# A change to a kernel

A Trainium2 kernel in raw Bass. Each change is traced through the code before it is run; then its result is given, and at the end why.

## The inputs

From the reference program:

~~~python
kernel_name = 'mk_vit_tower_d1_tok_img256_94b556'
~~~

The reference program's inputs, by name, type and shape:

~~~text
x: float32 [8, 3, 512, 512]
L0_tok_Wp: float32 [768, 256]
L0_tok_bp: float32 [256]
L0_tok_W1: float32 [2, 256]
L0_tok_b1: float32 [256]
L0_tok_W2: float32 [256, 256]
L0_tok_b2: float32 [256]
L0_attn_ln_gamma: float32 [256]
L0_attn_ln_beta: float32 [256]
L0_attn_W_qkv: float32 [768, 256]
L0_attn_W_gate: float32 [256, 256]
L0_attn_b_gate: float32 [256]
L0_attn_W_final: float32 [256, 256]
L0_attn_b_final: float32 [256]
L0_ffn_W1: float32 [256, 1024]
L0_ffn_b1: float32 [1024]
L0_ffn_Wg: float32 [1024, 8]
L0_ffn_bg: float32 [8]
L0_ffn_Wd: float32 [8, 1024, 256]
L0_ffn_bd: float32 [8, 256]
~~~

## The kernel

This version passes the check below. Parts that the changes do not touch are left out, as marked.

~~~python
from contextlib import ExitStack
import concourse.bass as bass
from concourse import mybir
F32 = mybir.dt.float32
F32R = mybir.dt.float32r
I32 = mybir.dt.int32
ALU = mybir.AluOpType
ACT = mybir.ActivationFunctionType
AX_X = mybir.AxisListType.X
P = 128
IMAGES = 8
TOKENS = 1024
TILES = TOKENS // P
ALL_TILES = IMAGES * TILES
D = 256
DC = D // P
KC = 3 * 16 * 16 // P
HALF = TOKENS // 2
HEADS, HD = 8, 32
GROUPS = HEADS // 4
STEPS = HEADS * TILES
HID = 1024
HC = HID // P
EXPERTS = 8
SLOTS = ALL_TILES + EXPERTS
ROW = HID + D + 4
PROB = HID + D
USED = SLOTS - 1
GUARD = 4
RING = 6
# ... lines 31 to 37 stand in the diff
SR = 2
O_BANK, SPARE = 4, 6
EPS = 1e-5
SCALE = float(HD) ** -0.5
def vit_layer_kernel(nc, x, w_patch, pos_in, pos_w1, pos_w2, pos_bias, ln_gamma, ln_beta, w_qk, w_v,
                     w_gate, b_gate, w_final, b_final, w_ffn1, b_ffn1, w_router, b_router, w_down,
                     b_down, identity, pick_in, upper, rank, slot_start, column, token_id, out):
    token_rows = nc.dram_tensor("token_rows", (ALL_TILES * P, ROW), F32).ap()
    table = nc.dram_tensor("slot_table", (SLOTS - ALL_TILES + EXPERTS * ALL_TILES, P), F32).ap()
    table_flat = table.rearrange("s (p o) -> (s p) o", o=1)
    block_view = token_rows.rearrange("(b h j r) d -> b h r j d", b=IMAGES, h=2, r=BLK)
    rows_view = token_rows.rearrange("(b t p) d -> b p t d", b=IMAGES, t=TILES)
    out_rows = out.rearrange("b t d -> (b t) d")
    with ExitStack() as ctx:
        def sem(name):
            return ctx.enter_context(nc.semaphore(name))
        def tensor(stack, name, shape, dt=F32):
            return stack.enter_context(nc.sbuf_tensor(name, shape, dt))
        ps = ctx.enter_context(nc.psum_tensor("ps", [P, 8, 512], F32))
        ident = tensor(ctx, "ident", [P, P])
        wf1 = tensor(ctx, "wf1", [P, 2, DC, HID], F32R)
        bf1 = tensor(ctx, "bf1", [P, HC])
        ones = tensor(ctx, "ones", [P, P], F32R)
        up = tensor(ctx, "up", [P, P])
        rnk = tensor(ctx, "rnk", [P, EXPERTS])
        brt = tensor(ctx, "brt", [P, EXPERTS])
        sst = tensor(ctx, "sst", [P, SLOTS])
        tid = tensor(ctx, "tid", [P, ALL_TILES])
        rl = tensor(ctx, "rl", [P, TILES, EXPERTS])
        ee = tensor(ctx, "ee", [P, TILES, EXPERTS])
        pos = tensor(ctx, "pos", [P, TILES, EXPERTS])
        oh = tensor(ctx, "oh", [P, GUARD + TILES + 1, EXPERTS])
        oh_half = tensor(ctx, "oh_half", [P, 2, GUARD + TILES // 2 + 1, EXPERTS])
        run = tensor(ctx, "run", [P, 3, GUARD + TILES + 1, EXPERTS])
        red = tensor(ctx, "red", [P, 4, TILES])
        prob = tensor(ctx, "prob", [P, TILES, ROW - PROB])
        addr_f = tensor(ctx, "addr_f", [P, TILES])
        addr_i = tensor(ctx, "addr_i", [P, TILES], I32)
        base = tensor(ctx, "base", [P, 2, EXPERTS])
        part = tensor(ctx, "part", [P, 3])
        sa = ExitStack()
# ... lines 79 to 96 stand in the diff
        turned = ExitStack()
        nt = tensor(turned, "nt", [P, DC, TOKENS])
        pr = tensor(turned, "pr", [P, PR, TOKENS])
        turned.close()
        rear = ExitStack()
        nt_high = tensor(rear, "nt_high", [P, DC, TOKENS], F32R)
        nt_low = tensor(rear, "nt_low", [P, DC, TOKENS], F32R)
        staged_b = tensor(rear, "staged_b", [P, CB, 4, BLK])
        ht = tensor(rear, "ht", [P, HC, HALF])
        rear.close()
        over = ExitStack()
        over_rear = tensor(over, "over_rear", [P, 5, 2 * TOKENS])
        wr = tensor(over, "wr", [P, HC, 32])
        vecs = tensor(over, "vecs", [P, 3, DC])
        gamma, beta, bgate = vecs[:, 0, :], vecs[:, 1, :], vecs[:, 2, :]
        hbgate = tensor(over, "hbgate", [P, DC])
        pick = tensor(over, "pick", [P, EXPERTS])
        bst = tensor(over, "bst", [P, 3, TILES, 6])
        mv = tensor(over, "mv", [P, 3, TILES, 2])
        rstd = tensor(over, "rstd", [P, 3, TILES])
        vare = tensor(over, "vare", [P, 3, TILES])
        half_neg = tensor(over, "half_neg", [P, 2, TILES])
        nmax = tensor(over, "nmax", [P, 16])
# ... lines 120 to 125 stand in the diff
        staged = (staged_b, staged_a)
        posin = pr[0:3, 0, :]
# ... lines 128 to 134 stand in the diff
        tab = rows[0:SLOTS, RING - 1, 0:P]
        slot_from = tensor(sc, "slot_from", [P, SLOTS], I32)
        slot_to = tensor(sc, "slot_to", [P, SLOTS], I32)
        slot_expert = tensor(sc, "slot_expert", [P, SLOTS], I32)
        slot_f = tensor(sc, "slot_f", [P, 2, SLOTS])
        cnt_i = tensor(sc, "cnt_i", [P, 2, EXPERTS], I32)
        cnt = tensor(sc, "cnt", [P, 7, EXPERTS])
        row_i = tensor(sc, "row_i", [P, 1], I32)
        place_i = tensor(sc, "place_i", [P, 2, TILES // 2], I32)
        place_f = tensor(sc, "place_f", [P, 3, TILES // 2])
        row_hot = rows[:, RING - 2, 0:TILES // 2 * P].rearrange("p (t n) -> p t n", t=TILES // 2)
# ... lines 146 to 160 stand in the diff
            S[name] = sem(name)
        def both(name):
            return S[name + "0"], S[name + "1"]
        x_in = both("x_in")
        stacked = [[S[f"stack{g}{hh}"] for hh in range(4)] for g in range(GROUPS)]
        qk_parts = qk[:].rearrange("p w a t -> p (w a) t")
        STACK = ((0, 3, 2), (1, 3, 1), (0, 4, 3))
# ... lines 168 to 182 stand in the diff
                eng.wait_ge(S[name] if isinstance(name, str) else name, value)
        def hold(eng, name, value):
            if not isinstance(value, int):
                value = eng.to_reg(value)
                eng.wait_ge(S["setup"], 1)
# ... lines 188 to 196 left out
        EMBED_AT = {8 + m: divmod(m, 3) for m in range(24)}
# ... lines 198 to 208 left out
        WEIGH_AT = {k: [(i, j) for i in range(15) if i != 7 for j in range(4)
                        if k == min(4 * i + 5 + j // 2 * 2, (i // TILES + 1) * G_STEPS - 1)] for k in range(STEPS)}
        assert max(EMBED_AT) < G_STEPS and max(LOW0_AT) < STEPS
        block = ctx.enter_context(nc.Block())
        @block.sync
        def _(sp):
            for dst, src in ((posin, pos_in), (posw1, pos_w1)):
                sp.dma_start(dst, src).then_inc(S["pos_in0"], 16)
            for t in range(2):
                sp.dma_start(xt[:, t], x[0, t]).then_inc(x_in[t], 16)
            for t in range(2, TILES):
                sp.dma_start(x_first[:, t - 2], x[0, t]).then_inc(S[f"x_first{t // 2 - 1}"], 16)
            for dst, src in ((vecs[:, 0, :], ln_gamma), (vecs[:, 1, :], ln_beta), (vecs[:, 2, :], b_gate),
                             (ident[:], identity), (wqk[:], w_qk), (wv[:], w_v), (wg[:], w_gate)):
                sp.dma_start(dst, src).then_inc(S["early"], 16)
            for dst, src in ((bfin[:], b_final), (wf1_in, w_ffn1), (wfin[:], w_final), (bf1[:], b_ffn1),
                             (wr[:], w_router), (pick[:], pick_in), (up[:], upper), (rnk[:], rank), (brt[:], b_router),
                             (sst[:], slot_start), (tid[:], token_id)):
                sp.dma_start(dst, src).then_inc(S["consts"], 16)
            def load_tile(b, t):
                sp.dma_start(xt[:, t % 2], x[b, t]).then_inc(x_in[t % 2], 16)
            def load_rest(b):
                for t in range(2, TILES):
                    hold(sp, "emb_mm", b * TILES + t - 1)
                    load_tile(b, t)
            def store_hidden(b, u):
                hf, kg = u // 2, u % 2
                hold(sp, "hu_done", b * 16 + 4 * u + 4)
                for i in range(P // BLK):
                    at_col = kg * HALF + i * P
                    sp.dma_start(block_view[b, hf, :, :, at_col:at_col + P],
                                 staged[kg][i * BLK:(i + 1) * BLK].rearrange("r j k c -> r j (k c)")
                                 ).then_inc(row_out[kg], 16)
            def load_stack(b, g):
                hold(sp, "qk_lo", b * 8 + 4 * (g + 1))
                hold(sp, "score_mm", b * STEPS + g * G_STEPS)
                for hh in range(4):
                    src = slice(32 * hh, 32 * hh + 32)
                    for r, (first, end, step) in enumerate(STACK):
                        sp.dma_start(st[32 * r:32 * r + 32, :, hh, :].bitcast(F32),
                                     qk_parts[src, first:end:step, :].bitcast(F32)).then_inc(stacked[g][hh], 16)
            def store_prob(b):
# ... lines 251 to 261 stand in the diff
                    for t in range(2):
                        hold(sp, "emb_mm", b * TILES + 7 + t)
                        load_tile(b + 1, t)
                    load_rest(b + 1)
                load_stack(b, 1)
# ... lines 267 to 287 stand in the diff
            sp.wait_ge(S["ff_mm"], 16 * IMAGES)
            sp.dma_start(bd[:], b_down[None, :, :].broadcast_to([P, EXPERTS, D])).then_inc(S["bd_in"], 16)
            for i in range(2):
                sp.wait_ge(y_out[i], 16 * ((USED + 1 - i) // 2))
        @block.gpsimd
        def _(pool):
            nc.gpsimd.memset(half_neg[:], -0.5).then_inc(S["pow_ready"], 1)
            pool.wait_ge(S["pow_ready"], 1)
            def root_1(b):
                hold(pool, "var1", b + 1)
                nc.gpsimd.tensor_scalar(vare[:, 0], mv[:, 0, :, 1], EPS, None, ALU.add).then_inc(S["eps1"], 1)
                nc.gpsimd.tensor_scalar(vare[:, 1], mv[:, 0, :, 1], 1.0 + EPS, EPS * EPS, ALU.mult, ALU.add
                                        ).then_inc(S["eps1"], 1)
                wait(pool, "eps1", 2 * b + 2)
                nc.gpsimd.tensor_tensor(rstd[:, 0:2], vare[:, 0:2], half_neg[:], ALU.pow).then_inc(S["rstd1"], 1)
            def root_3(b):
                hold(pool, "var3", b + 1)
                nc.gpsimd.tensor_scalar(vare[:, 2], mv[:, 2, :, 1], EPS, None, ALU.add).then_inc(S["eps3"], 1)
                wait(pool, "eps3", b + 1)
# ... lines 307 to 313 stand in the diff
                nc.gpsimd.tensor_tensor(h, h, bfin[:, None, :].broadcast_to([P, TILES, D]), ALU.add
# ... lines 315 to 321 stand in the diff
            pool.wait_ge(S["zeroed"], 1)
            nc.gpsimd.dma_start(rows_zero, zero).then_inc(S["table_in"], 16)
            def place(b, unit, tiles):
                wait(pool, "table_in", 16)
                wait(pool, "addr_ready", unit + 1)
                for t in tiles:
                    nc.gpsimd.indirect_dma_start(
                        table_flat, bass.IndirectOffsetOnAxis(addr_i[:, t:t + 1], 0),
                        tid[:, b * TILES + t:b * TILES + t + 1], None,
# ... lines 331 to 337 stand in the diff
            def image(b, par, before, after):
                if before:
                    root_3(b - 1)
                if before:
                    store_rear(b - 1, 1 - par)
                if after:
                    front(b + 1, 1 - par)
# ... lines 345 to 356 stand in the diff
            pool.wait_ge(S["lg_done"], 2 * IMAGES)
            for i in range(STAGED):
                pool.wait_ge(row_out[i], 16 * IMAGES * 8)
            pool.wait_ge(S["table_out"], 16 * (ALL_TILES - TILES // 2))
            nc.gpsimd.indirect_dma_start(tab, None, table, bass.IndirectOffsetOnAxis(row_i[0:SLOTS, 0:1], 0)
                                         ).then_inc(S["tab_in"], 16)
            pool.wait_ge(S["slots_in"], 1)
            pool.wait_ge(S["h_out"], 16 * IMAGES)
            pool.wait_ge(S["prob_out"], 16 * IMAGES)
            def gather_rows(s):
                if s >= RING:
                    pool.wait_ge(y_out[s % 2], 16 * ((s - RING) // 2 + 1))
                nc.gpsimd.indirect_dma_start(
                    rows[:, s % RING, :], None, token_rows,
                    bass.IndirectOffsetOnAxis(slot_from[:, s:s + 1], 0)).then_inc(row_in[s % RING], 16)
            def scatter_rows(s):
                pool.wait_ge(S["y_ready"], s + 1)
                nc.gpsimd.indirect_dma_start(
                    out_rows, bass.IndirectOffsetOnAxis(slot_to[:, s:s + 1], 0), rows[:, s % RING, HID:PROB], None,
# ... lines 376 to 383 left out
        def _(pe):
            mm = nc.tensor.matmul
            def spare(j):
                return ps[:, SPARE + j % 2, :]
            def position(t):
                o = ps[:, 4 + t // 2, (t % 2) * D:(t % 2 + 1) * D]
                for c in range(DC):
                    last = mm(o, posr[:, c, t * P:(t + 1) * P], posw2[:, c, :], start=(c == 0), stop=(c == DC - 1),
                              skip_group_check=True)
                last.then_inc(S["pos_mm2"], 1)
            def first_embed(t):
# ... lines 395 to 398 left out
                source = xt[:, t] if t < 2 else x_first[:, t - 2]
                for k in range(KC):
                    last = mm(ps[:, t // 2, (t % 2) * D:(t % 2 + 1) * D], source[:, k, :], wp[:, k, :],
                              start=(k == 0), stop=(k == KC - 1), skip_group_check=True)
                last.then_inc(S["emb_mm"], 1)
            pe.wait_ge(S["pos_in0"], 16 * 2)
            for c in range(DC):
                for hf in range(2):
                    mm(ps[:, 4 + 2 * c + hf, :], posw1[:, c * P:(c + 1) * P], posin[:, hf * HALF:(hf + 1) * HALF],
# ... lines 408 to 417 left out
            def embed(b, t, part):
                if part == 0:
                    wait(pe, x_in[t % 2], b * 64 - 32 + 16 * (t // 2))
                    if t >= 2:
                        wait(pe, "emb_h", b * TILES + t - 1)
                for k in range(2 * part, 2 * part + 2):
                    last = mm(spare(t)[:, 0:D], xt[:, t % 2, k, :], wp[:, k, :], start=(k == 0), stop=(k == KC - 1))
                if part == 2:
                    last.then_inc(S["emb_mm"], 1)
            def turn(b, j):
                hf, w = j // 4, j % 4
                wait(pe, ("n_ready", "a_ready")[w // 2], b + 1)
# ... lines 430 to 435 left out
                last.then_inc(S["tr_mm"], 1)
            def project(b, g, j, c):
# ... lines 438 to 440 left out
                last = mm(spare(j), wqk[:, c, w * D + g * P:w * D + (g + 1) * P],
                          nt[:, c, hf * HALF:(hf + 1) * HALF], start=(c == 0), stop=(c == DC - 1))
                if c == DC - 1:
                    last.then_inc(S["qk_mm"], 1)
            def score(b, k):
                g, i, hh = k // G_STEPS, (k % G_STEPS) // 4, k % 4
                if k % G_STEPS < 4:
                    wait(pe, stacked[g][hh], (b + 1) * 3 * 16)
                if k >= SR:
                    wait(pe, "exp_done", b * STEPS + k - SR + 1)
                for j in range(2):
                    last = mm(ps[:, 2 * (k % SR) + j, :], stq[:, hh, i * P:(i + 1) * P],
                              stk[:, hh, j * 512:(j + 1) * 512], start=True, stop=True)
                last.then_inc(S["score_mm"], 1)
            def weigh(b, gi, j):
                i = gi % TILES
                if j == 0:
                    wait(pe, "vs_ready", b * 16 + gi + 1)
                    if i == 0:
                        wait(pe, "og_ready", b * 4 + 2 * (gi // TILES))
                for hh in range(4):
                    last = mm(ps[32 * hh:32 * hh + 32, O_BANK + j // 2, (j % 2) * D:(j % 2 + 1) * D], vs[:, gi % 2, hh, :],
                              pr[:, (4 * gi + hh) % PR, j * D:(j + 1) * D],
                              start=(i == 0 and j % 2 == 0), stop=(i == TILES - 1), skip_group_check=True)
                if j == 3:
                    last.then_inc(S["pv_mm"], 1)
            def values(b, g, h):
# ... lines 468 to 476 left out
                last.then_inc(S["v_mm"], 1)
            def gates(b, c2, hf, c):
                last = mm(spare(hf), wg[:, c, c2 * P:(c2 + 1) * P],
                          at[:, c, hf * HALF:(hf + 1) * HALF], start=(c == 0), stop=(c == DC - 1))
                if c == DC - 1:
                    last.then_inc(S["g_mm"], 1)
# ... lines 483 to 497 left out
            def norm_turn(b, exps):
                for j in range(4):
                    hf, c = j // 2, j % 2
                    if c == 0:
                        wait(pe, "xn_ready", 2 * b + hf + 1)
# ... lines 503 to 522 left out
            def turn_logits(b, hf, bank):
# ... lines 524 to 527 left out
                last.then_inc(S["lg2_mm"], 1)
            def router(b):
# ... lines 530 to 538 left out
                for k in range(1, HC):
                    if k == 2:
                        wait(pe, "lg_done", b * 2 + 1)
# ... lines 542 to 546 left out
            def prefix(unit, o):
# ... lines 548 to 552 left out
                mm(o[:, 0:count * EXPERTS], ones[:].bitcast(F32),
                   sums[:, GUARD:GUARD + count].rearrange("p t e -> p (t e)"), start=False, stop=True).then_inc(S["r_mm"], 1)
            def front_start(b):
# ... lines 556 to 559 left out
                for j in range(4):
                    for c in range(DC):
# ... lines 562 to 567 left out
            def image(b, par, before, after):
# ... lines 569 to 575 left out
                for j in range(2):
# ... lines 577 to 580 left out
                    for c in range(DC):
                        gates(b, 0, j, c)
                for k in range(STEPS):
                    if k == G_STEPS:
                        if after:
                            wait(pe, "emb_h", (b + 1) * TILES + TILES)
                        else:
                            wait(pe, "qk_lo", b * 8 + 8)
                        if before:
                            norm_turn(b - 1, b * STEPS + G_STEPS)
# ... lines 591 to 604 left out
                    if after and k in EMBED_AT:
                        t, part = EMBED_AT[k]
                        if t < 2 and part == 0:
                            wait(pe, "qk_lo", b * 8 + 7 + t)
                        embed(b + 1, t, part)
                    if k in GATE_AT:
                        hf, c = GATE_AT[k]
                        if before and hf == 0 and c == 0:
                            wait(pe, "lg_done", b * 2)
                        gates(b, 1, hf, c)
                    if after and k in TURN_AT:
# ... lines 616 to 618 left out
                    if before and k == PREFIX_AT:
                        if after:
# ... lines 621 to 624 left out
                    if after and k in QK0_AT:
# ... lines 626 to 631 left out
                    if after and k in VALUE_AT:
# ... lines 633 to 640 left out
            norm_turn(IMAGES - 1, IMAGES * STEPS)
# ... lines 642 to 646 left out
            mm(ps[:, 2, 0:SLOTS], tab, ident[0:SLOTS, 0:SLOTS], start=True, stop=False)
            pe.wait_ge(S["hot_ready"], 1)
            for t in range(TILES // 2):
                last = mm(ps[:, 2, 0:SLOTS], row_hot[:, t, :], slot_hot[:, t, :], start=False, stop=(t == TILES // 2 - 1))
# ... lines 651 to 662 left out
            def expert_rows(s):
                wait(pe, "y_ready", s - 1)
                e = pe.value_load(slot_expert[0:1, s:s + 1], min_val=0, max_val=EXPERTS - 1)
                o = ps[:, 4 + s % 2, 0:D]
                for k in range(HC):
# ... lines 668 to 674 stand in the diff
            pe.wait_ge(S["wd_low"], WD_PIECES)
            for s in range(USED):
                if s + 1 < USED:
                    turn_rows(s + 1)
                expert_rows(s)
        @block.scalar
        def _(act):
            actv = nc.scalar.activation
# ... lines 683 to 686 left out
            nc.scalar.dma_start(posbias, pos_bias[None, :, :].broadcast_to([P, 2, D])).then_inc(S["pos_in1"], 16)
            for j in range(4):
                act.wait_ge(S["pos_mm"], j + 1)
                actv(posr[:, j // 2, (j % 2) * HALF:(j % 2 + 1) * HALF], ps[:, 4 + j, :], ACT.Relu).then_inc(S["pos_relu"], 1)
            act.wait_ge(S["early"], 16 * N_EARLY)
            def turned(b, j):
                hf, w = j // 4, j % 4
                wait(act, "tr_mm", b * 8 + j + 1)
                if w < 2:
                    actv(nt[:, w, hf * HALF:(hf + 1) * HALF], spare(j), ACT.Identity,
                         bias=beta[:, w:w + 1], scale=gamma[:, w:w + 1]).then_inc(S["tr_read"], 1)
                else:
                    actv(at[:, w - 2, hf * HALF:(hf + 1) * HALF], spare(j), ACT.Identity).then_inc(S["tr_read"], 1)
            def high(b, g, j):
                hf, w = j // 2, j % 2
                wait(act, "qk_mm", b * 8 + 4 * g + j + 1)
                if j == 0:
                    for hh in range(4):
                        if g == 0:
                            wait(act, stacked[1][hh], b * 3 * 16)
                        else:
                            wait(act, stacked[0][hh], (b + 1) * 3 * 16)
                actv(qk[:, w, 0, hf * HALF:(hf + 1) * HALF], spare(j), ACT.Identity,
                     scale=(SCALE if w == 0 else 1.0)).then_inc(S["qk_hi"], 1)
            def gated_tanh(b, c, hf):
                wait(act, "g_mm", b * 4 + 2 * c + hf + 1)
                actv(gate[:, c, hf * HALF:(hf + 1) * HALF], spare(hf), ACT.Tanh,
                     bias=hbgate[:, c:c + 1], scale=0.5).then_inc(S["g_tanh"], 1)
            def valued(b, g, h):
                wait(act, "v_mm", b * 4 + 2 * g + h + 1)
                wait(act, "vs_ready", b * 16 - 8 * (1 - g))
                actv(v[:, 4 * h:4 * h + 4, g * P:(g + 1) * P], spare(h).rearrange("p (t d) -> p t d", t=4), ACT.Identity,
# ... lines 719 to 738 stand in the diff
                    actv(nt_high[:, j % 2, (j // 2) * HALF:(j // 2 + 1) * HALF], ps[:, j, :], ACT.Identity).then_inc(S["xt_high"], 1)
                for hf in range(2):
                    for k in range(HC):
                        bank = 1 if hf == 1 and k == 0 else k
                        wait(act, "ff_mm", b * 16 + 8 * hf + k + 1)
                        if hf == 1:
# ... lines 745 to 752 stand in the diff
            for j in range(8):
                turned(0, j)
            for j in range(4):
                high(0, 0, j)
            for h in range(2):
                valued(0, 0, h)
            act.wait_ge(S["consts"], 16 * N_CONSTS)
            actv(wf1[:, 0], wf1_in, ACT.Identity).then_inc(S["wf1_high"], 1)
            def image(b, par, before, after):
# ... lines 762 to 769 left out
                for k in range(STEPS):
                    if k == G_STEPS and before:
                        router(b - 1)
                    wait(act, "max_done", b * STEPS + k + 1)
                    if before and k == G_STEPS + 2:
                        wait(act, "lg2_mm", b * 2)
# ... lines 776 to 780 left out
                    if k >= PR:
                        wait(act, "pv_mm", b * 16 + (k - PR) // 4 + 1)
                    actv(pr[:, k % PR, :], ps[:, 2 * (k % SR):2 * (k % SR) + 2, :].rearrange("p a n -> p (a n)"),
                         ACT.Exp, bias=nmax[:, k % 16:k % 16 + 1], accum_out=rsum[:, k % 16:k % 16 + 1]
                         ).then_inc(S["exp_done"], 1)
                    if after and k in TURN_AT:
# ... lines 787 to 791 left out
                    if k in QK1_AT and QK1_AT[k][1] == 1:
                        high(b, 1, QK1_AT[k][0])
                    if after and k in QK0_AT and QK0_AT[k][1] == 1:
                        high(b + 1, 0, QK0_AT[k][0])
# ... lines 796 to 805 stand in the diff
                for c in range(2):
                    wait(act, "gt_mm", 2 * s + c + 1)
                    if c == 0:
                        wait(act, "y_mm", s - 1)
                    actv(hg[:, s % 2, 0, 4 * c:4 * c + 4, :].rearrange("p k n -> p (k n)"),
                         ps[:, 2 * (s % 2) + c, :], ACT.Identity).then_inc(S["hg_high"], 1)
        @block.vector
        def _(dve):
# ... lines 814 to 818 left out
            V.tensor_tensor(posbias[:, 0], posbias[:, 0], posbias[:, 1], ALU.add).then_inc(S["pos_sum"], 1)
# ... lines 820 to 824 left out
            def stats(src, b, ln):
                for t in range(TILES):
                    last = V.bn_stats(bst[:, ln - 1, t, :], src[:, t, :])
                last.then_inc(S[f"stats{ln}"], 1)
                aggregate(b, ln)
            def aggregate(b, ln):
                hold(dve, f"stats{ln}", b + 1)
                for t in range(TILES):
                    last = V.bn_aggr(mv[:, ln - 1, t, :], bst[:, ln - 1, t, :])
                last.then_inc(S[f"var{ln}"], 1)
            def normalise(dst, src, b, ln, done):
                hold(dve, "rstd1", b + 1)
                for t in range(TILES):
                    last = V.tensor_scalar(dst[:, t, :], src[:, t, :], mv[:, 0, t, 0:1], rstd[:, ln - 1, t:t + 1],
                                           ALU.subtract, ALU.mult)
                last.then_inc(S[done], 1)
            def embedded(b, par, t):
                wait(dve, "emb_mm", b * TILES + (t + 1 if b else t // 2 * 2 + 2))
# ... lines 843 to 857 stand in the diff
                V.scalar_tensor_tensor(
                    qk[:, w, 1, hf * HALF:(hf + 1) * HALF], spare(j), SCALE if w == 0 else 1.0,
                    qk[:, w, 0, hf * HALF:(hf + 1) * HALF].bitcast(F32), ALU.mult, ALU.subtract
                ).then_inc(S["qk_lo"], 1)
            def scale_v(b, gi):
                g, i = gi // TILES, gi % TILES
                col = (4 * gi) % 16
                wait(dve, "exp_done", b * STEPS + 4 * gi + 4)
                V.reciprocal(rinv[:, gi % 2, :], rsum[:, col:col + 4]).then_inc(S["rinv_done"], 1)
                wait(dve, "rinv_done", b * 16 + gi + 1)
                wait(dve, "pv_mm", b * 16 + gi - 1)
                V.tensor_tensor(vs[:, gi % 2], v[:, i, g * P:(g + 1) * P].rearrange("p (a d) -> p a d", a=4),
                                rinv[:, gi % 2, :, None].broadcast_to([P, 4, HD]), ALU.mult).then_inc(S["vs_ready"], 1)
            def gated(b, g):
                wait(dve, "pv_mm", b * 16 + 8 * (g + 1))
                wait(dve, "g_tanh", b * 4 + 2 * (g + 1))
                for j in range(2):
                    piece = gate[:, g, j * 512:(j + 1) * 512]
# ... lines 876 to 882 stand in the diff
                    V.tensor_tensor(h[:, j * 512:(j + 1) * 512], h[:, j * 512:(j + 1) * 512], spare(j), ALU.add
                                    ).then_inc(S["fin_h"], 1)
                    if j > 0:
                        stats_3(b, par, j - 1)
                stats_3(b, par, 3)
                aggregate(b, 3)
# ... lines 889 to 902 stand in the diff
            def low_norm(b):
                for j in range(4):
                    piece = slice((j // 2) * HALF, (j // 2 + 1) * HALF)
                    wait(dve, "xt_high", b * 4 + j + 1)
                    V.tensor_tensor(nt_low[:, j % 2, piece], ps[:, j, :], nt_high[:, j % 2, piece].bitcast(F32), ALU.subtract
                                    ).then_inc(S["xt_read"], 1)
            def block_turn(b, hf, k):
# ... lines 910 to 913 left out
                V.transpose(staged[kg][:, :, k % 4, :], ht[:, k, :].rearrange("p (j r) -> p j r", r=BLK)
                            ).then_inc(S["hu_done"], 1)
            def logit_sums(b, hf):
                wait(dve, "lg_mm", b * 2 + hf + 1)
                if hf == 1:
                    wait(dve, "lg2_mm", b * 2 + 1)
                V.tensor_copy(lt, spare(0)).then_inc(S["lt_ready"], 1)
            def keep_logits(b, hf):
                wait(dve, "lg2_mm", b * 2 + hf + 1)
                V.tensor_tensor(rl[:, 4 * hf:4 * hf + 4, :], spare(hf)[:, 0:4 * EXPERTS].rearrange("p (t e) -> p t e", e=EXPERTS),
                                brt[:, None, :].broadcast_to([P, 4, EXPERTS]), ALU.add).then_inc(S["lg_done"], 1)
# ... lines 925 to 930 left out
            def route(unit, i):
# ... lines 932 to 934 left out
                wide = [P, count, EXPERTS]
# ... lines 936 to 938 left out
                if i == 0:
                    wait(dve, "lg_done", 2 * unit + 2 if whole else unit + IMAGES)
                    link(V.reduce_max(red[:, 0, tiles], rl[:, tiles], AX_X))
                elif i == 1:
# ... lines 943 to 945 left out
                    V.tensor_tensor(ee[:, tiles], rl[:, tiles], red[:, 0, tiles, None].broadcast_to(wide), ALU.subtract
# ... lines 947 to 957 left out
                elif i in (5, 6, 7):
# ... lines 959 to 961 left out
                    ins = V.tensor_tensor(run[:, i - 5, GUARD:GUARD + count + 1, :], src[:, GUARD - first:GUARD + count + 1 - first, :],
                                          src[:, GUARD - second:GUARD + count + 1 - second, :], ALU.add)
# ... lines 964 to 970 left out
                elif i == 9:
                    linked()
                    wait(dve, "prob_out", 16 * min(unit, IMAGES - 1))
                    V.reciprocal(prob[:], red[:, 2, :, None].broadcast_to([P, TILES, ROW - PROB])).then_inc(S["prob_ready"], 1)
                elif i == 10:
                    wait(dve, "r_mm", unit + 1)
                    linked()
                    link(V.tensor_tensor(pos[:, tiles], places[:, 0:count * EXPERTS].rearrange("p (t e) -> p t e", e=EXPERTS),
                                         base[:, unit % 2, None, :].broadcast_to(wide), ALU.add))
                    V.tensor_tensor(base[:, 1 - unit % 2, :], places[:, count * EXPERTS:(count + 1) * EXPERTS],
                                    base[:, unit % 2, :], ALU.add).then_inc(S["r_read"], 1)
# ... lines 982 to 997 left out
            for t in range(TILES):
                if t % 2 == 0:
                    wait(dve, "pos_mm2", t + 2)
                    V.tensor_tensor(posb[:, t:t + 2, :], ps[:, 4 + t // 2, :].rearrange("p (t d) -> p t d", t=2),
                                    posbias[:, 0, None, :].broadcast_to([P, 2, D]), ALU.add).then_inc(S["pos_done"], 1)
                    wait(dve, "pos_done", t // 2 + 1)
# ... lines 1004 to 1012 stand in the diff
                low(0, 0, j)
            dve.wait_ge(S["wf1_high"], 1)
            V.tensor_tensor(wf1[:, 1], wf1_in, wf1[:, 0].bitcast(F32), ALU.subtract).then_inc(S["setup"], 1)
            dve.wait_ge(S["consts"], 16 * N_CONSTS)
            V.tensor_scalar(base[:, 0, :], rnk[:], -float(ALL_TILES * P), float(EXPERTS * ALL_TILES * P), ALU.mult, ALU.add)
            V.tensor_scalar(part[:, 0:1], tid[:, 0:1], float(ALL_TILES * P), None, ALU.add)
            link(V.tensor_scalar(part[:, 1:2], tid[:, 0:1], float(ALL_TILES * P), float(P), ALU.add, ALU.mult))
            linked()
            def image(b, par, before, after):
                if before:
                    scale_v(b - 1, 15)
                    gated(b - 1, 1)
                    added(b - 1, 1 - par)
                for k in range(STEPS):
                    if k == G_STEPS:
# ... lines 1028 to 1030 left out
                        if after:
                            norm_1(b + 1, 1 - par)
# ... lines 1033 to 1035 left out
                        if before:
                            for c in range(4, HC):
# ... lines 1038 to 1040 left out
                        if after:
                            norm_2(b + 1, 1 - par, before)
                        gated(b, 0)
                        if before:
                            for c in range(HC):
                                block_turn(b - 1, 1, c)
                    wait(dve, "score_mm", b * STEPS + k + 1)
# ... lines 1048 to 1059 left out
                    if before and k in NORM_AT:
                        norm_3(b - 1, 1 - par, NORM_AT[k])
                    if k in LOW1_AT:
                        low(b, 1, LOW1_AT[k])
                    if after and k in EMBED_AT and EMBED_AT[k][1] == 2:
                        embedded(b + 1, 1 - par, EMBED_AT[k][0])
                    if after and k in LOW0_AT:
# ... lines 1067 to 1075 left out
            for hf in range(2):
                for c in range(HC):
# ... lines 1078 to 1088 left out
            link(V.tensor_scalar(cnt[:, 5, :], rnk[:], float(ALL_TILES * P), -float(EXPERTS * ALL_TILES * P), ALU.mult, ALU.add))
            linked()
            link(V.tensor_tensor(cnt[:, 1, :], final_base, cnt[:, 5, :], ALU.add))
            linked()
            link(V.tensor_scalar(cnt_i[:, 0, :], cnt[:, 1, :], float(P - 1), None, ALU.add))
# ... lines 1094 to 1100 left out
            V.tensor_tensor_scan(cnt[:, 3, :], cnt[:, 0, :], cnt[:, 2, :], 0.0, ALU.mult, ALU.add)
            link(V.tensor_scalar(cnt[:, 4, :], cnt[:, 2, :], -1.0 / P, float(ALL_TILES), ALU.mult, ALU.add))
            linked()
            link(V.scalar_tensor_tensor(cnt[:, 1, :], cnt[:, 3, :], part[:, 1:2], cnt[:, 4, :], ALU.is_le, ALU.mult))
            linked()
            link(V.reduce_sum(part[:, 2:3], cnt[:, 1, :], AX_X))
            linked()
            V.tensor_tensor(row_i[:], part[:, 2:3], part[:, 0:1], ALU.add).then_inc(S["row_ready"], 1)
# ... lines 1109 to 1111 left out
            each = [P, TILES // 2, EXPERTS]
            link(V.tensor_tensor(cnt[:, 6, :], cnt[:, 3, :], cnt[:, 2, :], ALU.subtract))
            linked()
            link(V.tensor_tensor(cnt[:, 6, :], cnt[:, 6, :], cnt[:, 5, :], ALU.add))
            linked()
            link(V.tensor_tensor(pos[:, half], pos[:, half], cnt[:, 6, None, :].broadcast_to(each), ALU.add))
# ... lines 1118 to 1143 left out
            V.tensor_scalar(slot_expert[:], slot_f[:, EXPERTS % 2, :], float(EXPERTS - 1), None, ALU.min).then_inc(S["slots_ready"], 1)
            dve.wait_ge(S["tab_mm"], 1)
            V.tensor_scalar(slot_from[:], ps[:, 2, 0:SLOTS], float(ALL_TILES * P), float(ALL_TILES * P - 1), ALU.add, ALU.min)
            V.tensor_scalar(slot_to[:], ps[:, 2, 0:SLOTS], float(ALL_TILES * P), None, ALU.add).then_inc(S["slots_in"], 1)
# ... lines 1148 to 1154 left out
            def expert_bias(s):
# ... lines 1156 to 1158 left out
                V.scalar_tensor_tensor(stream, bd[:, bass.ds(e, 1), :].rearrange("p o d -> p (o d)"),
                                       rows[:, s % RING, PROB:PROB + 1], stream, ALU.mult, ALU.add).then_inc(S["bias_done"], 1)
            def expert_sum(s):
# ... lines 1162 to 1164 left out
                V.scalar_tensor_tensor(stream, ps[:, 4 + s % 2, 0:D], rows[:, s % RING, PROB:PROB + 1], stream,
                                       ALU.mult, ALU.add).then_inc(S["y_ready"], 1)
            dve.wait_ge(S["slots_ready"], 1)
            dve.wait_ge(S["bd_in"], 16)
# ... lines 1169 to 1227 left out
~~~

## The check

Each version is built for the chip and then run in the instruction-level simulator with its race detector on. The run must end, and the outputs must be finite and agree with the reference within bounds. A version can fail by a data race, a semaphore race, a deadlock, NaN or inf, wrong values, a read of memory that it has not written, or a refusal by the build. The simulator fills memory that was never written with NaN and refuses most reads of bytes that still belong to an earlier tile.

## Change 1, to the kernel above

~~~diff
--- before.py
+++ after.py
@@ -31,7 +31,6 @@
 STAGED = 2
 BLK = 32
 CB = HALF // BLK
-WD_BUFFERS = 4
 WD_PIECES = 2 * EXPERTS
 G_STEPS = STEPS // GROUPS
 PR = 8
@@ -79,18 +78,19 @@
         posb = tensor(sa, "posb", [P, TILES, D])
         wp = tensor(sa, "wp", [P, KC, D])
         wv = tensor(sa, "wv", [P, DC, D])
+        hres_0 = tensor(sa, "hres_0", [P, TILES, D])
+        qk = tensor(sa, "qk", [P, 2, 2, TOKENS], F32R)
+        a = tensor(sa, "a", [P, TILES, D])
         wqk = tensor(sa, "wqk", [P, DC, 2 * D])
+        at = tensor(sa, "at", [P, DC, TOKENS])
+        wg = tensor(sa, "wg", [P, DC, D])
         bfin = tensor(sa, "bfin", [P, D])
-        wg = tensor(sa, "wg", [P, DC, D])
-        qk = tensor(sa, "qk", [P, 2, 2, TOKENS], F32R)
-        v = tensor(sa, "v", [P, TILES, D])
         vs = tensor(sa, "vs", [P, 2, 4, HD])
         st = tensor(sa, "st", [96, 2, 4, TOKENS], F32R)
-        hres = tensor(sa, "hres", [P, 2, TILES, D])
+        v = tensor(sa, "v", [P, TILES, D])
+        gate = tensor(sa, "gate", [P, DC, TOKENS])
+        hres_1 = tensor(sa, "hres_1", [P, TILES, D])
         n = tensor(sa, "n", [P, TILES, D])
-        gate = tensor(sa, "gate", [P, DC, TOKENS])
-        a = tensor(sa, "a", [P, TILES, D])
-        at = tensor(sa, "at", [P, DC, TOKENS])
         staged_a = tensor(sa, "staged_a", [P, CB, 4, BLK])
         wfin = tensor(sa, "wfin", [P, DC, D])
         xt = tensor(sa, "xt", [P, 2, KC, P])
@@ -120,6 +120,7 @@
         rsum = tensor(over, "rsum", [P, 16])
         rinv = tensor(over, "rinv", [P, 2, 4])
         over.close()
+        hres = (hres_0, hres_1)
         stq, stk = st[:, 0], st[:, 1]
         xt_flat = xt[:].rearrange("p a k n -> p (a k n)")
         lt = xt_flat[:, 0:HALF]
@@ -128,7 +129,8 @@
         posw1 = pr[0:3, 1, 0:D]
         sa.close()
         sc = ExitStack()
-        wd = tensor(sc, "wd", [P, EXPERTS, 2, HC, D], F32R)
+        wd_low = tensor(sc, "wd_low", [P, EXPERTS, HC, D], F32R)
+        wd_high = tensor(sc, "wd_high", [P, EXPERTS, HC, D], F32R)
         hg = tensor(sc, "hg", [P, 2, 2, HC, P], F32R)
         bd = tensor(sc, "bd", [P, EXPERTS, D])
         rows = tensor(sc, "rows", [P, RING, ROW])
@@ -146,15 +148,14 @@
         slot_hot = rows[:, RING - 2, TILES // 2 * P:TILES // 2 * (P + SLOTS)].rearrange("p (t n) -> p t n", t=TILES // 2)
         col = rows[:, RING - 2, HID:HID + P]
         sc.close()
-        wd_raw = wd[:, EXPERTS - 1].rearrange("p a k d -> p (a k d)").rearrange(
-            "p (i k d) -> p i k d", i=WD_BUFFERS, k=HC // 2).bitcast(F32)
+        wd = (wd_high, wd_low)
         S = {}
         for name in ("consts early setup pos_in0 pos_in1 x_first0 x_first1 x_first2 wp_in pos_mm pos_relu pos_mm2 pos_sum pos_done x_in0 x_in1 emb_mm emb_h "
                      "stats1 stats3 var1 var3 eps1 eps3 rstd1 rstd3 pow_ready "
                      "a_ready n_ready xn_ready tr_mm tr_read h_sum ha_ready qk_mm qk_hi qk_lo v_mm v_read "
                      "g_mm g_tanh stack00 stack01 stack02 stack03 stack10 stack11 stack12 stack13 score_mm max_done exp_done rinv_done vs_ready "
                      "pv_mm og_ready fin_mm fin_h h_out xt_mm xt_high xt_read ff_mm ff_act lg_mm lt_ready "
-                     "lg2_mm lg_done bd_in wd_in0 wd_in1 wd_in2 wd_in3 wd_high wd_low "
+                     "lg2_mm lg_done bd_in wd_in0 wd_in1 wd_in2 wd_in3 wd_in4 wd_in5 wd_in6 wd_in7 wd_high wd_low "
                      "chain r_sub r_exp r_oh r_mm r_read prob_ready prob_out addr_ready table_in table_out row_ready tab_in tab_mm slots_ready zeroed oh_zero col_in hot_ready "
                      "wf1_high hu_done row_out0 row_out1 bias_done row_in0 row_in1 row_in2 row_in3 "
                      "row_in4 row_in5 gt_mm hg_high hg_low y_mm y_ready y_out0 y_out1 slots_in").split():
@@ -168,15 +169,15 @@
         y_out = both("y_out")
         row_in = [S[f"row_in{i}"] for i in range(RING)]
         row_out = [S[f"row_out{i}"] for i in range(STAGED)]
-        wd_in = [S[f"wd_in{i}"] for i in range(WD_BUFFERS)]
+        wd_in = [S[f"wd_in{i}"] for i in range(EXPERTS)]
         def wd_piece(part, m):
-            return wd[:, m // 2, part, (m % 2) * (HC // 2):(m % 2 + 1) * (HC // 2), :]
+            return wd[part][:, m // 2, (m % 2) * (HC // 2):(m % 2 + 1) * (HC // 2), :]
         posr = nt
         posw2 = at[:, 0, 0:DC * D].rearrange("p (c d) -> p c d", c=DC)
         posbias = at[:, 1, 0:2 * D].rearrange("p (a d) -> p a d", a=2)
         x_first = pr[:, 2:7].rearrange("p a n -> p (a n)")[:, 0:(TILES - 2) * KC * P].rearrange(
             "p (t k n) -> p t k n", t=TILES - 2, k=KC)
-        wf1_in = hres[:, 1].rearrange("p (c t) d -> p c (t d)", c=DC)
+        wf1_in = hres[1].rearrange("p (c t) d -> p c (t d)", c=DC)
         N_CONSTS, N_EARLY = 11, 7
         def wait(eng, name, value):
             if not isinstance(value, int) or value > 0:
@@ -251,11 +252,30 @@
                 wait(sp, "prob_ready", b + 1)
                 sp.dma_start(rows_view[b, :, :, PROB:ROW], prob[:]).then_inc(S["prob_out"], 16)
             def load_down(m):
-                i = m % WD_BUFFERS
-                wait(sp, "wd_low", m + 1 - WD_BUFFERS)
+                if m == 0:
+                    sp.wait_ge(S["emb_h"], IMAGES * TILES)
+                if m == 2:
+                    sp.wait_ge(S["emb_mm"], IMAGES * TILES)
+                    sp.wait_ge(S["v_mm"], 4 * IMAGES)
+                if m == 4:
+                    sp.wait_ge(S["h_out"], 16 * (IMAGES - 1))
+                    sp.wait_ge(S["xn_ready"], 2 * (IMAGES - 1))
+                if m == 6:
+                    for hh in range(4):
+                        sp.wait_ge(stacked[1][hh], IMAGES * 3 * 16)
+                if m == 10:
+                    sp.wait_ge(S["h_sum"], IMAGES)
+                    sp.wait_ge(S["tr_mm"], 8 * IMAGES)
+                if m == 12:
+                    sp.wait_ge(S["qk_mm"], 8 * IMAGES)
+                if m == 13:
+                    sp.wait_ge(S["g_mm"], 4 * IMAGES)
+                if m == WD_PIECES - 1:
+                    sp.wait_ge(S["ha_ready"], IMAGES)
+                    sp.wait_ge(S["pv_mm"], 16 * IMAGES)
                 piece = w_down[m].rearrange("(i n) k d -> k n i d", n=BLK)
                 for k in range(P // BLK):
-                    sp.dma_start(wd_raw[k * BLK:(k + 1) * BLK, i], piece[k]).then_inc(wd_in[i], 16)
+                    sp.dma_start(wd_piece(1, m)[k * BLK:(k + 1) * BLK].bitcast(F32), piece[k]).then_inc(wd_in[m // 2], 16)
             def image(b, par, before, after):
                 load_stack(b, 0)
                 if after:
@@ -267,21 +287,17 @@
                 if before:
                     for u in range(4):
                         store_hidden(b - 1, u)
-                    if after:
-                        store_prob(b - 1)
+                        if not after:
+                            for m in range(2 * u, 2 * u + 2):
+                                load_down(m)
+                    if not after:
+                        for m in range(8, WD_PIECES - 1):
+                            load_down(m)
+                    store_prob(b - 1)
             over_images(sp, image)
-            sp.wait_ge(S["emb_mm"], IMAGES * TILES)
-            sp.wait_ge(S["h_sum"], IMAGES)
-            sp.wait_ge(S["g_mm"], 4 * IMAGES)
-            for m in range(4):
-                load_down(m)
-            store_prob(IMAGES - 2)
-            for m in range(4, 10):
-                load_down(m)
+            load_down(WD_PIECES - 1)
             for u in range(4):
                 store_hidden(IMAGES - 1, u)
-                for m in range(10 + 2 * u, min(12 + 2 * u, WD_PIECES)):
-                    load_down(m)
             sp.wait_ge(S["lg_done"], 2 * IMAGES)
             sp.dma_start(col, column).then_inc(S["col_in"], 16)
             store_prob(IMAGES - 1)
@@ -307,7 +323,7 @@
                 nc.gpsimd.tensor_tensor(rstd[:, 2], vare[:, 2], half_neg[:, 0], ALU.pow).then_inc(S["rstd3"], 1)
             def front(b, par):
                 root_1(b)
-                h = hres[:, par]
+                h = hres[par][:]
                 hold(pool, "a_ready", b + 1)
                 nc.gpsimd.tensor_tensor(h, h, a[:], ALU.add).then_inc(S["h_sum"], 1)
                 wait(pool, "h_sum", b + 1)
@@ -315,7 +331,7 @@
                                         ).then_inc(S["ha_ready"], 1)
             def store_rear(b, par):
                 hold(pool, "fin_h", b * 4 + 4)
-                nc.gpsimd.dma_start(rows_view[b, :, :, HID:PROB], hres[:, par]).then_inc(S["h_out"], 16)
+                nc.gpsimd.dma_start(rows_view[b, :, :, HID:PROB], hres[par][:]).then_inc(S["h_out"], 16)
             rows_zero = table.rearrange("(p q) n -> p (q n)", q=SLOTS - ALL_TILES)
             zero = gate[0:table.shape[0] // (SLOTS - ALL_TILES), 0, 0:(SLOTS - ALL_TILES) * P]
             nc.gpsimd.memset(zero, 0.0).then_inc(S["zeroed"], 1)
@@ -331,7 +347,7 @@
                         bounds_check=EXPERTS * ALL_TILES * P - 1, oob_is_err=False).then_inc(S["table_out"], 16)
             def split_down(m):
                 wait(pool, "wd_high", m + 1)
-                nc.gpsimd.tensor_tensor(wd_piece(1, m), wd_raw[:, m % WD_BUFFERS], wd_piece(0, m).bitcast(F32), ALU.subtract
+                nc.gpsimd.tensor_tensor(wd_piece(1, m), wd_piece(1, m).bitcast(F32), wd_piece(0, m).bitcast(F32), ALU.subtract
                                         ).then_inc(S["wd_low"], 1)
             pool.wait_ge(S["consts"], 16 * N_CONSTS)
             front(0, 0)
@@ -345,12 +361,12 @@
                 if before:
                     place(b - 1, b - 1, range(TILES))
             over_images(pool, image)
-            for m in range(WD_BUFFERS):
+            for m in range(6):
                 split_down(m)
             root_3(IMAGES - 1)
             store_rear(IMAGES - 1, (IMAGES - 1) % 2)
             pool.wait_ge(S["xn_ready"], 2 * IMAGES)
-            for m in range(WD_BUFFERS, WD_PIECES):
+            for m in range(6, WD_PIECES):
                 split_down(m)
             place(IMAGES - 1, IMAGES - 1, range(TILES // 2))
             pool.wait_ge(S["row_ready"], 1)
@@ -668,7 +684,7 @@
                     if k % 4 == 0:
                         wait(pe, "hg_low", 2 * s + k // 4 + 1)
                     for h_part, w_part in ((0, 0), (0, 1), (1, 0)):
-                        last = mm(o, hg[:, s % 2, h_part, k, :], wd[:, bass.ds(e, 1), w_part, k, :],
+                        last = mm(o, hg[:, s % 2, h_part, k, :], wd[w_part][:, bass.ds(e, 1), k, :],
                                   start=(k == 0 and h_part == w_part), stop=(k == HC - 1 and h_part == 1))
                 last.then_inc(S["y_mm"], 1)
             turn_rows(0)
@@ -719,20 +735,18 @@
                      scale=0.5).then_inc(S["v_read"], 1)
             def high_down(m):
                 if m == 0:
-                    wait(act, "ha_ready", IMAGES)
-                    for hh in range(4):
-                        wait(act, stacked[1][hh], IMAGES * 3 * 16)
-                if m == 4:
-                    wait(act, "pv_mm", IMAGES * 16)
+                    wait(act, "score_mm", IMAGES * STEPS)
+                if m == 8:
+                    wait(act, "vs_ready", IMAGES * 16)
                 if m == 10:
                     wait(act, "fin_mm", IMAGES * 4)
+                if m == 12:
+                    wait(act, "xn_ready", IMAGES * 2)
+                    wait(act, "h_out", 16 * IMAGES)
+                if m == 14:
                     wait(act, "xt_mm", IMAGES * 4)
-                    wait(act, "h_out", 16 * IMAGES)
-                if m >= WD_PIECES - 2:
-                    wait(act, "wd_low", m - 1)
-                i = m % WD_BUFFERS
-                wait(act, wd_in[i], (m // WD_BUFFERS + 1) * 16 * (P // BLK))
-                actv(wd_piece(0, m), wd_raw[:, i], ACT.Identity).then_inc(S["wd_high"], 1)
+                wait(act, wd_in[m // 2], 2 * 16 * (P // BLK))
+                actv(wd_piece(0, m), wd_piece(1, m).bitcast(F32), ACT.Identity).then_inc(S["wd_high"], 1)
             def router(b):
                 for j in range(4):
                     wait(act, "xt_mm", b * 4 + j + 1)
@@ -745,8 +759,8 @@
                             wait(act, "lg_mm", b * 2 + 1)
                         wait(act, "hu_done", b * 16 + 8 * hf + k - 7)
                         actv(ht[:, k, :], spare(bank), ACT.Gelu, bias=bf1[:, k:k + 1]).then_inc(S["ff_act"], 1)
-                        if b == IMAGES - 1 and k % 2 == 0 and HC * hf + k >= 2:
-                            high_down(7 + (HC * hf + k) // 2)
+                        if b == IMAGES - 1 and hf == 0 and k % 2 == 1:
+                            high_down(12 + k // 2)
             def exponentials(r):
                 wait(act, "r_sub", r + 1)
                 actv(ee[:], ee[:], ACT.Exp).then_inc(S["r_exp"], 1)
@@ -796,10 +810,9 @@
                     if after and k in VALUE_AT:
                         valued(b + 1, 0, VALUE_AT[k])
             over_images(act, image)
-            for m in range(8):
+            for m in range(12):
                 high_down(m)
             router(IMAGES - 1)
-            high_down(WD_PIECES - 1)
             exponentials(IMAGES)
             act.wait_ge(S["wd_low"], WD_PIECES)
             for s in range(USED):
@@ -843,15 +856,15 @@
                 if t == 0:
                     wait(dve, "h_out", b * 16 - 16)
                 source = spare(t)[:, 0:D] if b else ps[:, t // 2, (t % 2) * D:(t % 2 + 1) * D]
-                V.tensor_tensor(hres[:, par, t, :], source, posb[:, t, :], ALU.add).then_inc(S["emb_h"], 1)
+                V.tensor_tensor(hres[par][:, t, :], source, posb[:, t, :], ALU.add).then_inc(S["emb_h"], 1)
             def norm_1(b, par):
                 wait(dve, "emb_h", b * TILES + TILES)
-                stats(hres[:, par], b, 1)
+                stats(hres[par], b, 1)
             def norm_2(b, par, before):
                 if before:
                     wait(dve, "xt_mm", b * 4 - 4)
-                normalise(n, hres[:, par], b, 2, "n_ready")
-                normalise(a, hres[:, par], b, 1, "a_ready")
+                normalise(n, hres[par], b, 2, "n_ready")
+                normalise(a, hres[par], b, 1, "a_ready")
             def low(b, g, j):
                 hf, w = j // 2, j % 2
                 wait(dve, "qk_hi", b * 8 + 4 * g + j + 1)
@@ -876,7 +889,7 @@
                     V.scalar_tensor_tensor(piece, piece, 1.0, ps[:, O_BANK + j, :], ALU.add, ALU.mult
                                            ).then_inc(S["og_ready"], 1)
             def added(b, par):
-                h = hres[:, par].rearrange("p t d -> p (t d)")
+                h = hres[par].rearrange("p t d -> p (t d)")
                 wait(dve, "ha_ready", b + 1)
                 for j in range(4):
                     wait(dve, "fin_mm", b * 4 + j + 1)
@@ -889,14 +902,14 @@
             def stats_3(b, par, j):
                 wait(dve, "fin_h", b * 4 + j + 1)
                 for t in (2 * j, 2 * j + 1):
-                    last = V.bn_stats(bst[:, 2, t, :], hres[:, par, t, :])
+                    last = V.bn_stats(bst[:, 2, t, :], hres[par][:, t, :])
                 if j == 3:
                     last.then_inc(S["stats3"], 1)
             def norm_3(b, par, t):
                 if t == 0:
                     wait(dve, "tr_mm", b * 8 + 16 if not isinstance(b, int) or b < IMAGES - 1 else b * 8 + 8)
                     hold(dve, "rstd3", b + 1)
-                last = V.tensor_scalar(n[:, t, :], hres[:, par, t, :], mv[:, 2, t, 0:1], rstd[:, 2, t:t + 1],
+                last = V.tensor_scalar(n[:, t, :], hres[par][:, t, :], mv[:, 2, t, 0:1], rstd[:, 2, t:t + 1],
                                        ALU.subtract, ALU.mult)
                 if t % 4 == 3:
                     last.then_inc(S["xn_ready"], 1)
@@ -1004,9 +1017,9 @@
                 embedded(0, 0, t)
                 if t >= 1:
                     wait(dve, "emb_h", t)
-                    V.bn_stats(bst[:, 0, t - 1, :], hres[:, 0, t - 1, :])
+                    V.bn_stats(bst[:, 0, t - 1, :], hres[0][:, t - 1, :])
             wait(dve, "emb_h", TILES)
-            V.bn_stats(bst[:, 0, TILES - 1, :], hres[:, 0, TILES - 1, :]).then_inc(S["stats1"], 1)
+            V.bn_stats(bst[:, 0, TILES - 1, :], hres[0][:, TILES - 1, :]).then_inc(S["stats1"], 1)
             aggregate(0, 1)
             norm_2(0, 0, False)
             for j in range(4):
~~~

### Trace

1. Hunks in order.
- Constants: `WD_BUFFERS` goes.
- The `sa` stack is reordered, and `hres` becomes `hres_0` and `hres_1`.
- `hres = (hres_0, hres_1)` is added.
- `wd` is split into `wd_low` and `wd_high`, each [P, 8, 8, 256]. The staging view `wd_raw` goes.
- Semaphores `wd_in4` to `wd_in7` are new. `wd_in` is now per expert.
- `wd_piece` and `wf1_in` are re-indexed.
- `load_down` gets new waits and writes straight into `wd_low`.
- In the SP image and tail, loads 0 to 14 move into the last image and load 15 comes after it. `store_prob(6)` moves into the image.
- Pool: `hres[par][:]`, in-place `split_down`, and six splits before `root_3(7)` instead of four.
- PE: `wd[w_part][:, bass.ds(e, 1), k, :]`.
- ACT: new waits in `high_down`; pieces 0 to 11 before `router(7)`, 12 to 15 inside it.
- DVE: `hres[par]` indexing only.

2. Layout of `sa` in KiB per partition: posb 0-8, wp 8-14, wv 14-16, hres_0 16-24, qk 24-40, a 40-48, wqk 48-52, at 52-60, wg 60-62, bfin 62-63, vs 63-64, st 64-96, v 96-104, gate 104-112, hres_1 112-120, n 120-128, staged_a 128-136, wfin 136-138, xt 138-144. The total is 144 as before, so later tensors keep their places. In `sc`, wd_low is 0-64, wd_high 64-128 and hg starts at 128, also as before. Space does not change.

3. One piece is 4 x 256 x 4 = 4 KiB. Piece m of wd_low is at 4m, and piece m of wd_high at 64+4m. The table of what each load overwrites: m0-1 posb, m2-3 wp and wv, m4-5 hres_0, m6-9 qk, m10-11 a, m12 wqk, m13-14 at, m15 wg, bfin and vs. SP runs in order, so each wait also covers later pieces.

4. Do the load waits cover the last readers?
- m0: `emb_h` 64 counts every `embedded`, the reader of posb.
- m2: `emb_mm` 64 ends the reads of wp; `v_mm` 32 = 4 x 8 ends `values`.
- m4: image 6 uses hres_0, image 7 hres_1. `xn_ready` 14 is the last `norm_3(6, ...)`, after stats and `added` on the same engine through `rstd3`. `h_out` 112 ends the store of image 6.
- m6: each `stacked[1][hh]` reaches 8 x 48 = 384 only when the last group-1 stack has landed. `load_stack(7, 1)` had held for `qk_lo` 64, and group 0 was awaited by `high(b, 1, 0)`.
- m10: `h_sum` 8 is the Pool read of `a`, `tr_mm` 64 the PE read.
- m12: `qk_mm` 64 ends `project`.
- m13: `g_mm` 32 ends `gates`, which read at and wg.
- m15: `ha_ready` 8 ends bfin, `pv_mm` 128 ends the reads of vs. The TensorE page of the Trainium skill says matmuls complete in program order, so the last increment covers them all.
Every region closes.

5. Can `h_out` 112 be met by pieces of the image-7 store? The DMA page of the Trainium skill warns that two DMAs in flight on one semaphore mix their increments. Store 7 is issued by `store_rear(IMAGES - 1, ...)`, after `split_down(4)`, which waits `wd_high` 5. That activation waits `wd_in[2]`, whose loads follow SP's wait on `h_out` 112. So store 7 cannot start before that wait is met. The count of six splits closes this.

6. Is `wd_in` ambiguous? Each of the 8 takes two pieces x 4 DMAs x 16 = 128, and ACT waits 2 * 16 * 4 = 128, the full total. No partial value is used.

7. ACT writes to wd_high: m0-7 st, m8-9 v, m10-11 gate, m12-13 hres_1, m14-15 n.
- `score_mm` 512 = 8 x 64 ends the reads of st.
- `vs_ready` 128 ends `scale_v`, the reader of v.
- `fin_mm` 32 covers the final matmuls. `gated` precedes them, and v and gate have no later printed reader.
- `xn_ready` 16 and `h_out` 128 end hres_1 for image 7.
- `xt_mm` 32 ends n.
All five are ordered.

8. In-place data path. The DMA fills `wd_piece(1, m)` as F32 bytes with shape [32, 4, 256], equal to `piece[k]`. ACT reads it and writes the rounded high part. Pool waits `wd_high` m+1, then writes raw minus high over the same addresses, element for element. ACT's read precedes that overwrite by the same semaphore. PE waits `wd_low` 16. `wd = (wd_high, wd_low)` gives part 0 high, part 1 low, as in `((0, 0), (0, 1), (1, 0))`. Values are unchanged; the moving operand keeps shape [P, 1, D]. All operands are SBUF, so Pool is legal.

9. Deadlock: SP in image 7. Loads 0 and 1 wait on `emb_h` 64, embedded during image 6. Load 2 sits between `store_hidden(6, 1)` and `store_hidden(6, 2)`: could `v_mm` 32 need the later stores? Those stores free staged buffers for image 7's hidden blocks, which need `router(7)`. Group-1 values feed image 7's own `valued`, well before that. Load 4 needs `norm_3(6)` and `store_rear(6)`, both ahead of the hidden blocks that `store_hidden(6, 0)` already awaited. `g_mm` 32 needs `lg_done` 14, the router of image 6, and no later SP command. The exact step of `values(7, 1, h)` is left out.

10. Does `store_prob(6)` before load 15 form a cycle? It waits `prob_ready` 7. In the earlier version it already preceded loads 4 to 7, which ACT needed before `router(7)`, so `prob_ready` 7 could not depend on that router. Now only load 15 is behind it, and ACT needs that at `high_down(14)`, inside the router.

11. ACT now waits `fin_mm` 32 before the router. The final matmuls need `gated(7, 1)`, whose `g_tanh` belongs to the image loop, and DVE `added`, whose `ha_ready` 8 came from `front(7)` in image 6. Neither needs the router. Pool's `root_3(7)` needs `wd_high` 6, reached before that wait. In the router, k = 1, 3, 5, 7 of hf 0 gives m = 12 to 15, each once. `h_out` 128 comes from Pool, which has the wait on `xn_ready` and the later splits only after that store. Load 15 waits `pv_mm` 128, also free of the router. No cycle appears.

12. Names. `store_prob(b - 1)` now covers 0 to 6, and image 7 is stored at the end, so `prob_out` still totals 128. `hres[1].rearrange` and `hres[par].rearrange` act on a tensor handle without `[:]`, where other lines write `xt[:].rearrange`. Is that method present on a handle? The printed code does not settle it, so a small build risk remains. Direct operands use `hres[par][:]`.

13. Forecast: no overwritten region lacks a wait on its last reader, and no wait closes a loop. The riskiest new access is the load of pieces 4 and 5 over `hres_0`, closed by `sp.wait_ge(S["h_out"], 16 * (IMAGES - 1))` with `xn_ready` 14, made unambiguous by `for m in range(6)` on Pool. A pass is expected, with the left-out PE order and the handle method as the remaining doubt.

Verdict before the run: it passes the check (chance of passing: 82 in 100).

### Result

The version passed the check. It also gave the right result on a Trainium2 chip.

## Why change 1 passed

A near version failed with a semaphore race:

~~~text
SemaphoreRace: Activation (I-18680) waits for semaphore $171 wd_in2 >= 64, which can be met by SP (I-583) (incremented it to 16), SP (I-584) (incremented it to 32), SP (I-585) (incremented it to 48), SP (I-586) (incremented it to 64) and also by SP (I-587) (incremented it to 80), SP (I-588) (incremented it to 96), SP (I-589) (incremented it to 112), SP (I-590) (incremented it to 128): on hardware the wait may pass after either.
~~~

From that version to this one:

~~~diff
--- before.py
+++ after.py
@@ -746,5 +746,5 @@
                 if m == 14:
                     wait(act, "xt_mm", IMAGES * 4)
-                wait(act, wd_in[m // 2], (m % 2 + 1) * 16 * (P // BLK) if m < WD_PIECES - 2 else 2 * 16 * (P // BLK))
+                wait(act, wd_in[m // 2], 2 * 16 * (P // BLK))
                 actv(wd_piece(0, m), wd_piece(1, m).bitcast(F32), ACT.Identity).then_inc(S["wd_high"], 1)
             def router(b):
~~~

The weakest place is the wait for loaded weights. `load_down` now puts two pieces on one semaphore, `inc(wd_in[m // 2], 16)`. Each piece is four DMAs, so one adds 64 and the pair 128. SP issues pieces 4 and 5 back to back, with no wait between them.

ACT keeps this right with `wait(act, wd_in[m // 2], 2 * 16 * (P // BLK))`, the full 128 for either piece. The near version asked 64 for an even piece below 14. The message shows it: `wd_in2 >= 64`, with SP I-583 to I-586 counting to 64 and I-587 to I-590 to 128. These are likely the four DMAs of piece 4 and the four of piece 5.

The deciding rule is in the Trainium skill's DMA page: DMAs in flight on one semaphore mix their increments, so an early completion of piece 5 could fill the count while piece 4 is partly unlanded. The message agrees. No chip run of the near version is shown.

The kernel before the change also waited for partial totals, but `wait(sp, "wd_low", m + 1 - WD_BUFFERS)` held the next load on that semaphore until the earlier piece was consumed. That wait is gone, and the full total replaces it.

The trace in hindsight. The forecast was right. Step 6 decided it: 2 x 4 x 16 = 128, the whole total of each `wd_in`, with "No partial value is used".

Step 9 is false in "both ahead of the hidden blocks": `norm_3(6)` is ahead, but no hidden block awaits `store_rear(6)`. That store holds only for `fin_h` 28 and follows `root_3(6)` on Pool, so the wait on `h_out` 112 still ends.

Step 9 also rested on left-out lines for `values(7, 1, h)`. The result settles that doubt for this build, and settles step 12's doubt about `hres[par].rearrange`.

To carry over. When a change puts two DMA loads on one semaphore and leaves nothing that orders the later load's increments after the consumer's wait or after the earlier load's increments, check that every consumer waits for the full total of both; a partial total can be met by increments of the later load.
